# A change to a kernel

A Trainium2 kernel in Tile for eight cores. Each change is traced through the code before it is run; then its result is given, and at the end why.

## The inputs

From the reference program:

~~~python
kernel_name = 'mk_macaron_d1_jaxref_r8_d86179'
~~~

The reference program's inputs, by name, type and shape, before any split over the cores:

~~~text
L0_attn_x: bfloat16 [2, 1024, 128]
L0_attn_W_kv_down: bfloat16 [128, 128]
L0_attn_W_k_up: bfloat16 [128, 128]
L0_attn_W_v_up: bfloat16 [128, 128]
L0_attn_W_q: bfloat16 [128, 128]
L0_attn_W_q_rope: bfloat16 [128, 32]
L0_attn_W_k_rope: bfloat16 [128, 32]
L0_attn_W_o: bfloat16 [128, 128]
L0_ffn_gate_weight: bfloat16 [32, 128]
L0_ffn_gate_up_proj: bfloat16 [32, 192, 128]
L0_ffn_down_proj: bfloat16 [32, 128, 96]
~~~

## The kernel

This version passes the check below. Parts that the changes do not touch are left out, as marked.

~~~python
import numpy as np
import ml_dtypes
import concourse.bass as bass
from concourse import mybir
BF = mybir.dt.bfloat16
F = mybir.dt.float32
I32 = mybir.dt.int32
H = mybir.dt.float16
ACT = mybir.ActivationFunctionType
OP = mybir.AluOpType
AX = mybir.AxisListType
GROUPS = [list(range(8))]
P = 128
SCALE = 1.0 / float(np.sqrt(40.0))
BIG = -30000.0
SAFE = 60.0
# ... lines 17 to 20 left out
def _tables():
# ... lines 22 to 24 left out
    pcf = np.zeros((8, P, 264), np.float32)
    pcb = np.zeros((8, P, P), np.float32)
    il = np.arange(16)
# ... lines 28 to 55 left out
def ln(nc, wk, x, xn, epst, mhalf):
    st = wk.tile([P, 6], F, name="ln_st")
# ... lines 58 to 64 left out
def load(tc, s, ins, cp):
    nc = tc.nc
    pcf_h, pcb_h, cb_h = [nc.inline_tensor(a, name=n) for a, n in zip(_tables(), ("t_pcf", "t_pcb", "t_cb"))]
    s.xb = cp.tile([P, 2, P], BF, name="xb")
    s.cb = cp.tile([P, 276], BF, name="cb")
    s.pcf = cp.tile([P, 264], F, name="pcf")
# ... lines 71 to 76 left out
    s.wq = cp.tile([P, P], BF, name="wq")
    s.wqr = cp.tile([P, 32], BF, name="wqr")
    s.wop = cp.tile([P, 4, P], BF, name="wop")
    gu = ins["L0_ffn_gate_up_proj"]
    for g, eng in enumerate((nc.scalar, nc.sync)):
        eng.dma_start(out=s.wg[:, g, :, :], in_=gu[:, g * 96:(g + 1) * 96, :].rearrange("e (kj s) d -> e kj s d", s=3))
    pid = nc.sync.partition_id()
    nc.sync.dma_start(out=s.xb[:], in_=ins["L0_attn_x"].rearrange("b (i c) d -> i b c d", c=8)[:, :, bass.ds(pid, 1), :])
    s.warm = cp.tile([P, 1], F, name="warm")
# ... lines 86 to 108 left out
    s.idb = s.idt[:]
    s.onesb = s.one[:]
    s.ub = s.cb[:, 0:128]
# ... lines 112 to 114 left out
def load_late(tc, ins, s):
    wo = ins["L0_attn_W_o"].rearrange("(g h r) d -> h r g d", h=4, r=8)
    for h in range(4):
        tc.nc.sync.dma_start(out=s.wop[h * 32:h * 32 + 8, :, :], in_=wo[h])
def bcast(tc, dst, src, pat, view=None, stream=None):
    with tc.collective(replica_groups=GROUPS, shared_outs=[dst], sems=1, stream=stream) as cc:
        (recv,) = cc.sems
        n = cc.remote_dma_broadcast_einops(dst if view is None else view, src, remote_sem=recv, repeat=pat)
        cc.wait_inc(recv, n, acquire=[dst])
def route_local(nc, s, wk, ps, xnt32, mask, em, rec):
    pl = ps.tile([P, 32], F, tag="misc", name="pl")
# ... lines 126 to 129 left out
    sm = wk.tile([P, 1], F, name="sm")
# ... lines 131 to 145 left out
def route_global(nc, s, wk, ps, mall, b, em, wexp):
    pp = ps.tile([P, 32], F, tag="misc", name="pp")
    seq = [(s.lm[:, r, :], mall(r, b)) for r in range(8)]
    if b:
        seq += [(s.onesb, mall(r, 0)) for r in range(8)]
    for k, (a, m) in enumerate(seq):
        nc.tensor.matmul(pp[:], lhsT=a, rhs=m, start=(k == 0), stop=(k == len(seq) - 1))
    wkx = wk.tile([P, 32, 4], H, name="wkx")
    nc.vector.scalar_tensor_tensor(out=wkx[:], in0=pp[:, :, None].to_broadcast([P, 32, 4]), scalar=127.5, in1=em[:, :, None].to_broadcast([P, 32, 4]), op0=OP.is_lt, op1=OP.mult)
    pe = ps.tile([P, P], F, tag="misc", name="pe")
    nc.tensor.matmul(pe[:], lhsT=wkx[:].rearrange("p e k -> p (e k)"), rhs=s.idb, start=True, stop=True)
    nc.scalar.copy(out=wexp, in_=pe[:])
def chunk_w(s, gu, j):
    return s.wt[:].rearrange("p r f -> p (r f)")[:, bass.ds(gu * 24 + j, P, step=48)]
def general(tc, s, outs):
    nc = tc.nc
    with tc.sbuf_pool(name="g_c", bufs=1) as gp, tc.sbuf_pool(name="g_w", bufs=2) as wk, tc.psum_pool(name="g_ps", bufs=2) as ps:
        xt = gp.tile([P, 2, P], F, name="g_x")
        nc.vector.tensor_copy(out=xt[:], in_=s.xb[:])
        def lnt(b, xnt, xnt32=None):
            xn = wk.tile([P, P], F, name="g_xn")
            ln(nc, wk, xt[:, b, :], xn[:], None, s.mhalf[:])
            pt = ps.tile([P, P], F, tag="misc", name="g_pt")
# ... lines 169 to 172 left out
        def moe():
            mask = gp.tile([P, 2, 32], BF, name="g_mask")
            mall = gp.tile([P, 8, 2, 32], BF, name="g_mall")
            em = gp.tile([P, 2, 32], F, name="g_em")
            rec = gp.tile([P, 2], F, name="g_rec")
# ... lines 178 to 183 left out
            for b in range(2):
                wexp = wk.tile([P, P], H, name="g_wexp")
                route_global(nc, s, wk, ps, lambda r, bb: mall[:, r, bb, :], b, em[:, b, :], wexp[:])
                hw = wk.tile([P, 24, P], BF, name="g_hw")
                for j in range(24):
                    pgu = ps.tile([P, 2, P], F, tag="misc", name="g_pgu")
# ... lines 190 to 195 left out
                    nc.vector.tensor_mul(hw[:, j, :], h[:], wexp[:])
                po = ps.tile([P, P], F, tag="misc", name="g_po")
                for j in range(24):
                    nc.tensor.matmul(po[:], lhsT=hw[:, j, :], rhs=chunk_d(s, j), start=(j == 0), stop=(j == 23))
                nc.vector.scalar_tensor_tensor(out=xt[:, b, :], in0=po[:], scalar=rec[:, b:b + 1], in1=xt[:, b, :], op0=OP.mult, op1=OP.add)
        def attn():
# ... lines 202 to 204 left out
            nc.vector.reduce_sum(out=cv[:], in_=s.pcf[:, 256:264], axis=AX.X)
            nc.vector.tensor_scalar(out=iv[:], in0=iv[:], scalar1=cv[:], scalar2=-3.0e37, op0=OP.is_gt, op1=OP.mult)
            kl = gp.tile([P, 2, 2, P], H, name="g_kl")
            ql = gp.tile([P, 2, 2, P], H, name="g_ql")
            vl = gp.tile([P, 2, P], H, name="g_vl")
            ka = gp.tile([P, 8, 2, 2, P], H, name="g_ka")
            va = gp.tile([P, 8, 2, P], H, name="g_va")
            for b in range(2):
                xnt = wk.tile([P, P], H, name="g_xa")
                lnt(b, xnt[:])
                for base, dst in ((0, kl), (3, ql)):
                    pk = ps.tile([P, 3, P], F, tag="misc", name="g_pk")
                    for a in range(3):
                        nc.tensor.matmul(pk[:, a, :], lhsT=s.wkq[:, base + a, :], rhs=xnt[:], start=(a == 0), stop=(a == 2), skip_group_check=True)
                    ms = wk.tile([P, P], F, name="g_ms")
                    nk = wk.tile([P, 2, P], F, name="g_nk")
                    nc.vector.tensor_mul(ms[:], pk[:, 2, :], s.pcf[:, 128:256])
                    nc.vector.tensor_mul(nk[:], pk[:, 0:2, :], s.pcf[:, None, 0:128].to_broadcast([P, 2, P]))
                    nc.vector.tensor_add(dst[:, b], nk[:], ms[:, None, :].to_broadcast([P, 2, P]))
                pv = ps.tile([P, P], F, tag="misc", name="g_pv")
                nc.tensor.matmul(pv[:], lhsT=xnt[:], rhs=s.wv[:], start=True, stop=True)
                nc.scalar.copy(out=vl[:, b, :], in_=pv[:])
            bcast(tc, ka[:].rearrange("p r b a t -> p r (b a t)"), kl[:].rearrange("p b a t -> p (b a t)"), "R p f -> S p R f")
            bcast(tc, va[:].rearrange("p r b t -> p r (b t)"), vl[:].rearrange("p b t -> p (b t)"), "R p f -> S p R f")
            for b in range(2):
                at = wk.tile([P, 16, 32], BF, name="g_at")
                nc.vector.memset(at[:], 0.0)
                for h in range(16):
                    g, h4 = h // 4, h % 4
                    a, r0 = g // 2, (g % 2) * 64
                    qh = wk.tile([P, P], H, name="g_qh")
                    nc.vector.tensor_mul(qh[r0:r0 + 64], ql[r0:r0 + 64, b, a, :], s.mq[r0:r0 + 64, h4:h4 + 1].to_broadcast([64, P]))
                    sc = wk.tile([P, 8, P], F, name="g_sc")
                    for c4 in range(2):
                        pq = ps.tile([P, 4, P], F, tag="misc", name="g_pq")
                        nc.tensor.matmul(pq[:], lhsT=qh[r0:r0 + 64], rhs=ka[r0:r0 + 64, c4 * 4:c4 * 4 + 4, b, a, :], start=True, stop=True)
# ... lines 241 to 250 stand in the diff
                    wt = wk.tile([P, 8, P], BF, name="g_wt")
                    nc.vector.tensor_copy(out=wt[:], in_=pw[:])
                    po = ps.tile([P, 8], F, tag="misc", name="g_pav")
                    for c in range(8):
                        nc.tensor.matmul(po[:], lhsT=wt[:, c, :], rhs=va[:, c, b, h * 8:h * 8 + 8], start=(c == 0), stop=(c == 7))
                    nc.vector.reciprocal(out=sm[:], in_=sm[:])
                    nc.vector.tensor_scalar(out=at[:, h, 0:8], in0=po[:], scalar1=sm[:], scalar2=None, op0=OP.mult)
                pa = ps.tile([P, 4, P], BF, tag="misc", name="g_pa")
                for g in range(4):
                    nc.tensor.transpose(pa[:, g, :], at[:, 4 * g:4 * g + 4, :].rearrange("p a b -> p (a b)"), s.idb)
                att = wk.tile([P, 4, P], BF, name="g_att")
                nc.vector.tensor_copy(out=att[:], in_=pa[:])
                po2 = ps.tile([P, P], F, tag="misc", name="g_po2")
                for g in range(4):
# ... lines 265 to 269 left out
        for b in range(2):
            fb = wk.tile([P, P], BF, name="g_fb")
            fa = gp.tile([P, 8, P], BF, name=f"g_fa{b}")
            nc.vector.tensor_copy(out=fb[:], in_=xt[:, b, :])
            bcast(tc, fa[:], fb[:], "R p d -> S p R d")
            nc.sync.dma_start(out=outs[0][b].rearrange("(i c) d -> i c d", c=8), in_=fa[:])
def route_local(nc, s, wk, ps, xnt32, mask, em, rec):
    fin = route_mask(nc, s, wk, ps, xnt32, mask)
    fin(em, rec)
def route_mask(nc, s, wk, ps, xnt32, mask):
    pl = ps.tile([P, 32], F, tag="misc", name="pl")
    nc.tensor.matmul(pl[:], lhsT=xnt32, rhs=s.gt[:], start=True, stop=True)
    m8 = wk.tile([P, 8], F, name="m8")
    lg = wk.tile([P, 32], F, name="lg")
    rep = wk.tile([P, 32], F, name="rep")
    nc.vector.max(out=m8[:], in_=pl[:])
    nc.vector.tensor_copy(out=lg[:], in_=pl[:])
    nc.vector.match_replace(out=rep[:], in_to_replace=m8[:], in_values=lg[:], imm_value=-3.0e38)
    nc.vector.tensor_tensor(out=mask, in0=rep[:], in1=lg[:], op=OP.not_equal)
    def fin(em, rec):
        nm = wk.tile([P, 1], F, name="nm")
        th = wk.tile([P, 32], F, name="th")
        td = wk.tile([P, 32], F, name="td")
        sm = wk.tile([P, 1], F, name="sm")
        nc.vector.tensor_scalar(out=nm[:], in0=m8[:, 0:1], scalar1=-0.5, scalar2=None, op0=OP.mult)
        nc.scalar.activation(out=th[:], in_=lg[:], func=ACT.Tanh, scale=0.5, bias=nm[:])
        nc.vector.tensor_scalar(out=td[:], in0=th[:], scalar1=-1.0, scalar2=1.0, op0=OP.mult, op1=OP.add)
        nc.vector.reciprocal(out=td[:], in_=td[:])
# ... lines 298 to 310 stand in the diff
    nc.vector.scalar_tensor_tensor(out=wkx[:], in0=pp[:, :, None].to_broadcast([P, 32, 4]), scalar=127.5, in1=em[:, :, None].to_broadcast([P, 32, 4]), op0=OP.is_lt, op1=OP.mult)
    pe = ps.tile([P, P], F, tag="misc", name="pe")
    nc.tensor.matmul(pe[:], lhsT=wkx[:].rearrange("p e k -> p (e k)"), rhs=s.idb, start=True, stop=True)
    nc.scalar.copy(out=wexp, in_=pe[:])
def chunk_w(s, gu, j):
    return s.wt[j // 8][:].rearrange("p r f -> p (r f)")[:, bass.ds(gu * 8 + j % 8, P, step=16)]
# ... lines 317 to 329 stand in the diff
    nc.vector.tensor_mul(mq[:], m, cs[:, 1, :])
    nc.vector.tensor_mul(nq[:], n, cs[:, 0:1, :].to_broadcast([P, 2, P]))
    nc.vector.tensor_add(out, nq[:], mq[:, None, :].to_broadcast([P, 2, P]))
class Attention:
    def __init__(self, nc, tc, s, cp, wk, ps, cc, b, sems):
        self.nc, self.tc, self.s, self.wk, self.ps, self.cc, self.b = nc, tc, s, wk, ps, cc, b
        self.kl = cp.tile([P, 2, P], H, name=f"kl{b}")
        self.vl = cp.tile([P, P], H, name=f"vl{b}")
        self.ql = cp.tile([P, 2, P], H, name=f"ql{b}")
        self.qblk = cp.tile([P, 2, 4, P], H, name=f"qblk{b}")
# ... lines 340 to 348 stand in the diff
        for a in range(2):
            for kbs in ((0,), (1, 7), (2, 6), (3, 5)):
                self.tiles.append([(kb, a) for kb in kbs])
        self.tiles.append([(4, 0), (4, 1)])
        self.av = None
        self.live = {}
    def dsts(self):
        return [t[:] for t in (*self.kall, self.vall, self.sall)]
    def kview(self, a):
        return self.kl[:, a, :].rearrange("p (il kb) -> p kb il", kb=8)
    def send_k(self, a):
        gather(self.cc, self.sems[a], self.kall[a][:], self.kl[:, a, :], "R p f -> S p R f")
# ... lines 361 to 375 stand in the diff
            self.nc.vector.tensor_mul(self.qblk[:, a].rearrange("p h (x t) -> p h x t", t=32), self.ql[:, a, :].rearrange("p (x t) -> p x t", t=32)[:, None].to_broadcast([P, 4, 4, 32]),
# ... lines 377 to 386 stand in the diff
    def scores(self, n):
        nc, s = self.nc, self.s
        sc = self.ps.tile([P, 2, 512], F, tag="sc", name="sc", bufs=2)
        wt = self.wk.tile([P, 2, 512], BF, name="wt", bufs=3)
        lay, off = [], 0
        for kb, a in self.tiles[n]:
            nq = P - 16 * kb
            lay.append((kb, a, off, nq))
            off += 4 * nq
        for k, (kb, a, off, nq) in enumerate(lay):
            for gp in range(2):
                r = slice(64 * gp, 64 * gp + 64)
                o = sc[:, gp, off:off + 4 * nq].rearrange("p (h q) -> p h q", h=4)
                nc.tensor.matmul(o, lhsT=self.kall[a][:].rearrange("p r f -> p (r f)")[r, bass.ds(kb, P, step=8)], rhs=self.qblk[r, a, :, 16 * kb:P], start=(k == 0), stop=False, skip_group_check=True, tile_position=(64 * gp, 0))
        for k, (kb, a, off, nq) in enumerate(lay):
            for gp in range(2):
                r = slice(64 * gp, 64 * gp + 64)
                o = sc[:, gp, off:off + 4 * nq].rearrange("p (h q) -> p h q", h=4)
                nc.tensor.matmul(o[:, :, 0:16], lhsT=s.pcb[r, :], rhs=s.mrhs[r, None, :].to_broadcast([64, 4, 16]), start=False, stop=(k == len(lay) - 1), skip_group_check=True, tile_position=(64 * gp, 0))
        nc.scalar.activation(out=wt[:], in_=sc[:], func=ACT.Exp, scale=self.sct[:])
        self.live[n] = (wt, lay)
    def values(self, n):
        nc = self.nc
        wt, lay = self.live.pop(n)
        if self.av is None:
            self.av = self.ps.tile([P, 4, P], F, tag="av", name=f"av{self.b}", bufs=2)
        for k, (kb, a, off, nq) in enumerate(lay):
            for gp in range(2):
                g = 2 * a + gp
                for h in range(4):
                    nc.tensor.matmul(self.av[32 * h:32 * h + 32, g, 16 * kb:P], lhsT=self.vaug[:, kb, 4 * g + h, :], rhs=wt[:, gp, off + h * nq:off + (h + 1) * nq],
                                     start=(n == 0 and k == 0 and gp == 0), stop=(n == len(self.tiles) - 1 and k == len(lay) - 1 and gp == 1), skip_group_check=True, tile_position=(0, 32 * h))
    def finish(self, xin, xout):
        nc, s, wk = self.nc, self.s, self.wk
        t1 = wk.tile([P, 16, 32], F, name="t1")
        nc.vector.transpose(out=t1[:].rearrange("p a b -> p (a b)"), in_=self.av[:].rearrange("p a b -> p (a b)"))
        rc = wk.tile([P, 16], F, name="rc")
        nc.vector.reciprocal(out=rc[:], in_=t1[:, :, 8])
        nc.vector.tensor_mul(s.apad[:, :, 0:8], t1[:, :, 0:8], rc[:, :, None].to_broadcast([P, 16, 8]))
        at = wk.tile([P, 512], H, name="at")
        nc.vector.transpose(out=at[:], in_=s.apad[:].rearrange("p a b -> p (a b)"))
        po = self.ps.tile([P, P], F, tag="misc", name="pwo")
        for g in range(4):
            nc.tensor.matmul(po[:], lhsT=at[:, g * P:(g + 1) * P], rhs=s.wop[:, g, :], start=(g == 0), stop=(g == 3))
        nc.vector.tensor_add(xout, po[:], xin)
class Moe:
    def __init__(self, nc, s, cp, wk, ps, tag):
        self.nc, self.s, self.wk, self.ps = nc, s, wk, ps
        self.h = cp.tile([P, 24, P], H, name="h" + tag)
        self.hw = cp.tile([P, 24, P], H, name="hw" + tag)
        self.wexp = cp.tile([P, P], H, name="wexp" + tag)
        self.em = cp.tile([P, 32], F, name="em" + tag)
        self.rec = cp.tile([P, 1], F, name="rec" + tag)
        self.tag = tag
    def hidden(self, q, xnt, act=False):
        nc = self.nc
        pg = self.ps.tile([P, 2, 4, P], F, tag="sc", name="sc_gu", bufs=2)
        for gu in range(2):
            for j in range(4):
                nc.tensor.matmul(pg[:, gu, j, :], lhsT=chunk_w(self.s, gu, 4 * q + j), rhs=xnt, start=(j == 0), stop=(j == 3), skip_group_check=True)
        if act:
            sg = self.wk.tile([P, 4, P], H, name="sgh")
            uu = self.wk.tile([P, 4, P], H, name="uuh")
            nc.scalar.activation(out=sg[:], in_=pg[:, 0], func=ACT.Silu)
            nc.scalar.copy(out=uu[:], in_=pg[:, 1])
            nc.vector.tensor_mul(self.h[:, 4 * q:4 * q + 4, :], uu[:], sg[:])
        else:
# ... lines 454 to 461 stand in the diff
        for j in range(4 * q, 4 * q + 4):
            self.nc.tensor.matmul(self.po[:], lhsT=self.hw[:, j, :], rhs=chunk_d(self.s, j), start=(j == 0), stop=(j == 23))
    def add(self, xin, xout):
        self.nc.vector.scalar_tensor_tensor(out=xout, in0=self.po[:], scalar=self.rec[:], in1=xin, op0=OP.mult, op1=OP.add)
def gather(cc, sem, dst, src, pat, view=None):
    n = cc.remote_dma_broadcast_einops(dst if view is None else view, src, remote_sem=sem, repeat=pat)
    cc.wait_inc(sem, n, acquire=[dst])
def fast(tc, s, ins, outs, cp, wk, ps):
    nc = tc.nc
    s.apad = cp.tile([P, 16, 32], H, name="apad")
    x1 = cp.tile([P, P], F, name="x1")
    x2 = cp.tile([P, P], F, name="x2")
    fb = [cp.tile([P, P], BF, name=f"fb{b}") for b in range(2)]
    fa = [cp.tile([P, 8, P], BF, name=f"fa{b}") for b in range(2)]
    s.wt = [cp.tile([P, 8, 256], BF, name=f"wt{k}") for k in range(3)]
    wtl = cp.tile([P, 3, 16, 2, 8], BF, name="wtl")
# ... lines 478 to 488 stand in the diff
    def stats(x, tag):
        st = wk.tile([P, 6], F, name="ln_st")
        mv = cp.tile([P, 2], F, name="mv_" + tag)
        nc.vector.bn_stats(out=st[:], in_=x)
        nc.vector.bn_aggr(out=mv[:], in_=st[:])
        return mv
    def rstd(mv, tag):
        rs = cp.tile([P, 1], F, name="rs_" + tag)
        nc.gpsimd.tensor_scalar(out=rs[:], in0=mv[:, 1:2], scalar1=EPS, scalar2=None, op0=OP.add)
        nc.gpsimd.tensor_tensor(out=rs[:], in0=rs[:], in1=s.mhalf[:], op=OP.pow)
        return rs
    def norm(x, mv, rs):
        xn = wk.tile([P, P], F, name="xn")
        nc.vector.tensor_scalar(out=xn[:], in0=x, scalar1=mv[:, 0:1], scalar2=rs[:], op0=OP.subtract, op1=OP.mult)
        return xn
    def flip(xn):
        pt = ps.tile([P, P], F, tag="misc", name="ptx")
        nc.tensor.transpose(pt[:], xn[:], s.cf[:])
        return pt
    def f16(pt, tag, copy):
        xnt = cp.tile([P, P], H, name="xnt_" + tag)
        copy(out=xnt[:], in_=pt[:])
        return xnt
    def f32(pt, tag):
        x32 = cp.tile([P, P], F, name="x32_" + tag)
        nc.vector.tensor_copy(out=x32[:], in_=pt[:])
        return x32
    def emit(b, sem):
        gather(cc, sem, fa[b][:], fb[b][:], "R p d -> S p R d")
        nc.sync.dma_start(out=outs[0][b].rearrange("(i c) d -> i c d", c=8), in_=fa[b][:])
    a1 = Attention(nc, tc, s, cp, wk, ps, None, 1, None)
    a0 = Attention(nc, tc, s, cp, wk, ps, None, 0, None)
    shared = [t[:] for t in (*s.wt, s.dt, *mall, *fa)] + a1.dsts() + a0.dsts()
    dtl = nc.dram_tensor("down_t", [P, 3, P], BF)
    with tc.collective(replica_groups=GROUPS, shared_outs=shared, sems=16) as cc, tc.manual_schedule():
        S = list(cc.sems)
        a1.cc = a0.cc = cc
        a1.sems, a0.sems = S[8:12], S[12:16]
        load(tc, s, ins, cp)
# ... lines 528 to 592 stand in the diff
                nc.tensor.matmul(pk[:, a, :], lhsT=s.wkq[:, a, :], rhs=xnt, start=(a == 0), stop=False, skip_group_check=True)
            nc.tensor.matmul(pk[:, 3, :], lhsT=xnt, rhs=s.wv[:], start=False, stop=True, skip_group_check=True)
            return pk
        def queries(xnt):
            pq = ps.tile([P, 3, P], F, tag="misc", name="pq")
            for a in range(3):
                nc.tensor.matmul(pq[:, a, :], lhsT=s.wkq[:, 3 + a, :], rhs=xnt, start=(a == 0), stop=(a == 2), skip_group_check=True)
# ... lines 600 to 656 stand in the diff
        a1.values(3)
        a1.scores(5)
# ... lines 659 to 741 stand in the diff
~~~

## The check

Each version is built for the chip and then run in the instruction-level simulator with its race detector on. The run must end, and the outputs must be finite and agree with the reference within bounds. A version can fail by a data race, a semaphore race, a deadlock, NaN or inf, wrong values, a read of memory that it has not written, or a refusal by the build. The simulator fills memory that was never written with NaN and refuses most reads of bytes that still belong to an earlier tile. Tile gives a tile its slot at its first write; tiles of one tag take their slots in the order in which the code first writes them, while other ready work may be reordered; a deadlock over slots is found when the kernel is built.

## Change 1, to the kernel above

~~~diff
--- before.py
+++ after.py
@@ -241,10 +241,10 @@
                         nc.vector.tensor_add(sc[:, c4 * 4:c4 * 4 + 4, :], pq[:], iv[:, c4 * 4:c4 * 4 + 4, :])
                     mx = wk.tile([P, 1], F, name="g_mx")
                     nc.vector.tensor_reduce(out=mx[:], in_=sc[:], axis=AX.XY, op=OP.max)
-                    nc.vector.tensor_scalar(out=mx[:], in0=mx[:], scalar1=-SCALE, scalar2=None, op0=OP.mult)
+                    nc.vector.tensor_scalar(out=mx[:], in0=mx[:], scalar1=-1.0, scalar2=None, op0=OP.mult)
                     w = wk.tile([P, 8, P], BF, name="g_w")
                     sm = wk.tile([P, 1], F, name="g_sm")
-                    nc.scalar.activation(out=w[:], in_=sc[:], func=ACT.Exp, scale=SCALE, bias=mx[:], accum_out=sm[:])
+                    nc.scalar.activation(out=w[:], in_=sc[:], func=ACT.Exp, scale=1.0, bias=mx[:], accum_out=sm[:])
                     pw = ps.tile([P, 8, P], BF, tag="misc", name="g_pw")
                     for c in range(8):
                         nc.tensor.transpose(pw[:, c, :], w[:, c, :], s.idb)
@@ -298,13 +298,15 @@
         nc.vector.scalar_tensor_tensor(out=td[:], in0=th[:], scalar=1.0, in1=td[:], op0=OP.add, op1=OP.mult)
         nc.vector.scalar_tensor_tensor(out=em, in0=td[:], scalar=1.0, in1=mask, op0=OP.mult, op1=OP.mult, accum_out=sm[:])
         nc.vector.reciprocal(out=rec, in_=sm[:])
-        nc.vector.tensor_scalar(out=rec, in0=rec, scalar1=0.5, scalar2=None, op0=OP.mult)
     return fin
 def route_global(nc, s, wk, ps, mall, b, em, wexp):
     pp = ps.tile([P, 32], F, tag="misc", name="pp")
-    seq = [(s.lm[:, r, :], mall(r, b)) for r in range(8)]
+    ms = wk.tile([P, 8, 32], BF, name="msel")
+    nc.vector.tensor_mul(ms[:], mall(slice(0, 8), b), s.ltx[:])
+    seq = [(s.ub, mall(r, b)) for r in range(8)]
     if b:
         seq += [(s.onesb, mall(r, 0)) for r in range(8)]
+    seq += [(s.idb, ms[:, r, :]) for r in range(8)]
     for k, (a, m) in enumerate(seq):
         nc.tensor.matmul(pp[:], lhsT=a, rhs=m, start=(k == 0), stop=(k == len(seq) - 1))
     wkx = wk.tile([P, 32, 4], H, name="wkx")
@@ -317,13 +319,12 @@
 def chunk_d(s, j):
     return s.dt[:, (j % 8) * 3 + j // 8, :]
 def rope_k(nc, wk, cs, n, m, out):
-    eng = nc.vector
     ms = wk.tile([P, P], H, name="ms")
     nk = wk.tile([P, 2, P], H, name="nk")
-    eng.tensor_mul(ms[:], m, cs[:, 1, :])
-    eng.tensor_mul(nk[:], n, cs[:, 0:1, :].to_broadcast([P, 2, P]))
+    nc.vector.tensor_mul(ms[:], m, cs[:, 1, :])
+    nc.vector.tensor_mul(nk[:], n, cs[:, 0:1, :].to_broadcast([P, 2, P]))
     for a in range(2):
-        eng.tensor_add(out(a), nk[:, a, :].rearrange("p (kb il) -> p kb il", il=16), ms[:].rearrange("p (kb il) -> p kb il", il=16))
+        nc.vector.tensor_add(out(a), nk[:, a, :].rearrange("p (kb il) -> p kb il", il=16), ms[:].rearrange("p (kb il) -> p kb il", il=16))
 def rope_q(nc, wk, cs, n, m, out):
     mq = wk.tile([P, P], H, name="mq")
     nq = wk.tile([P, 2, P], H, name="nq")
@@ -340,9 +341,9 @@
         self.kall = [cp.tile([P, 8, P], H, name=f"kall{b}{a}") for a in range(2)]
         self.vall = cp.tile([P, 8, P], H, name=f"vall{b}")
         self.vaug = cp.tile([P, 8, 16, 32], H, name=f"vaug{b}")
-        self.st = cp.tile([P, 2], F, name=f"st{b}")
-        self.sall = cp.tile([P, 8, 2], F, name=f"sall{b}")
-        self.ok = cp.tile([P, 1], F, name=f"ok{b}")
+        self.st = cp.tile([P, 4], F, name=f"st{b}")
+        self.sall = cp.tile([P, 8, 4], F, name=f"sall{b}")
+        self.smx = cp.tile([P, 4], F, name=f"smx{b}")
         self.sct = cp.tile([P, 1], F, name=f"sct{b}")
         self.sems = sems
         self.tiles = []
@@ -361,15 +362,16 @@
     def send_v(self):
         gather(self.cc, self.sems[2], self.vall[:], self.vl[:].rearrange_multi_partition("(kb il) d -> kb il d", il=16), "R kb il d -> S R il kb d",
                view=self.vall[:].rearrange_multi_partition("(r il) kb d -> r il kb d", il=16))
-    def square(self):
-        nc = self.nc
-        sq = self.wk.tile([P, 4, P], BF, name="sq")
-        nc.vector.tensor_mul(sq[:, 0:2, :], self.kl[:], self.kl[:])
-        nc.vector.tensor_mul(sq[:, 2:4, :], self.ql[:], self.ql[:])
+    def square(self, k):
+        if k == 0:
+            self.sq = self.wk.tile([P, 4, P], BF, name="sq")
+        src = (self.kl, self.ql)[k]
+        self.nc.gpsimd.tensor_mul(self.sq[:, 2 * k:2 * k + 2, :], src[:], src[:])
+    def norms(self):
         self.pn = self.ps.tile([P, 4, P], F, tag="misc", name="pn")
-        nc.tensor.matmul(self.pn[:], lhsT=self.s.onesb, rhs=sq[:], start=True, stop=True)
+        self.nc.tensor.matmul(self.pn[:], lhsT=self.s.onesb, rhs=self.sq[:], start=True, stop=True)
     def send_stats(self):
-        self.nc.vector.tensor_reduce(out=self.st[:], in_=self.pn[:].rearrange("p (k a) t -> p k a t", k=2), axis=AX.XY, op=OP.max)
+        self.nc.vector.tensor_reduce(out=self.st[:, 0:2], in_=self.pn[:].rearrange("p (k a) t -> p k a t", k=2), axis=AX.XY, op=OP.max)
         gather(self.cc, self.sems[3], self.sall[:], self.st[:], "R p f -> S p R f")
     def spread_q(self):
         for a in range(2):
@@ -377,10 +379,8 @@
                                       self.s.mqx.rearrange("p (h t) -> p h t", t=32)[:, :, None, :].to_broadcast([P, 4, 4, 32]))
     def bound(self):
         nc = self.nc
-        smx = self.wk.tile([P, 2], F, name="smx")
-        nc.vector.tensor_reduce(out=smx[:], in_=self.sall[:].rearrange("p r f -> p f r"), axis=AX.X, op=OP.max)
-        nc.vector.tensor_mul(self.ok[:], smx[:, 0:1], smx[:, 1:2])
-        nc.vector.tensor_scalar(out=self.sct[:], in0=self.ok[:], scalar1=SAFE * SAFE * 40.0, scalar2=SCALE, op0=OP.is_le, op1=OP.mult)
+        nc.vector.tensor_reduce(out=self.smx[:], in_=self.sall[:].rearrange("p r f -> p f r"), axis=AX.X, op=OP.max)
+        nc.vector.tensor_scalar(out=self.sct[:], in0=self.smx[:, 0:1], scalar1=self.smx[:, 1:2], scalar2=SAFE * SAFE, op0=OP.mult, op1=OP.is_le)
     def fill_v(self):
         for half in range(2):
             self.nc.gpsimd.tensor_copy(out=self.vaug[:, 4 * half:4 * half + 4, :, 0:8], in_=self.vall[:, 4 * half:4 * half + 4, :].rearrange("p k (h r) -> p k h r", r=8))
@@ -454,8 +454,8 @@
             sg = self.wk.tile([P, 4, P], F, name="sg")
             nc.scalar.activation(out=sg[:], in_=pg[:, 0], func=ACT.Silu)
             nc.vector.tensor_mul(self.h[:, 4 * q:4 * q + 4, :], pg[:, 1], sg[:])
-    def weigh(self, q):
-        self.nc.vector.tensor_mul(self.hw[:, 4 * q:4 * q + 4, :], self.h[:, 4 * q:4 * q + 4, :], self.wexp[:, None, :].to_broadcast([P, 4, P]))
+    def weigh(self, q, pool=False):
+        (self.nc.gpsimd if pool else self.nc.vector).tensor_mul(self.hw[:, 4 * q:4 * q + 4, :], self.h[:, 4 * q:4 * q + 4, :], self.wexp[:, None, :].to_broadcast([P, 4, P]))
     def down(self, q):
         if q == 0:
             self.po = self.ps.tile([P, P], F, tag="misc", name="po")
@@ -478,11 +478,11 @@
     s.dt = cp.tile([P, 24, P], BF, name="dt")
     dtp = cp.tile([P, 3, P], BF, name="dtp")
     s.gt = cp.tile([P, 32], F, name="gt")
-    s.lm = cp.tile([P, 8, P], BF, name="lm")
+    s.ltx = cp.tile([P, 8, 32], BF, name="ltx")
     s.wkq = cp.tile([P, 6, P], H, name="wkq")
     s.wv = cp.tile([P, P], H, name="wv")
-    mask = [cp.tile([P, 34], BF, name=f"mask{k}") for k in range(2)]
-    mall = [cp.tile([P, 8, 34], BF, name=f"mall{k}") for k in range(2)]
+    mask = [cp.tile([P, 32], BF, name=f"mask{k}") for k in range(2)]
+    mall = [cp.tile([P, 8, 32], BF, name=f"mall{k}") for k in range(2)]
     m1, m3 = (Moe(nc, s, cp, wk, ps, k) for k in "13")
     at = {}
     ones = float(np.array([0x3C003C00], np.uint32).view(np.float32)[0])
@@ -528,65 +528,63 @@
         nc.vector.memset(s.apad[:].rearrange("p a b -> p (a b)").bitcast(F), 0.0)
         nc.vector.memset(s.wkq[:, 2, :], 0.0)
         nc.vector.memset(s.wkq[:, 5, :], 0.0)
+        nc.vector.memset(a0.st[:, 2:4], 0.0)
         nc.gpsimd.memset(a1.vaug[:].rearrange("p a b c -> p (a b c)").bitcast(F), ones)
         def wflip(k, copy):
             pw = ps.tile([P, 2, 16, 8], BF, tag="misc", name="pw")
             for g in range(2):
                 nc.tensor.transpose(pw[:, g, :, :].rearrange("p a b -> p (a b)"), s.wg[:, g, k, :], s.idb)
             copy(out=wtl[:, k].rearrange("p e g j -> p g e j"), in_=pw[:])
+            gather(cc, S[k], s.wt[k][:], wtl[:, k].rearrange("p e g j -> p (e g j)"), "R p f -> S p R f")
         wflip(0, nc.vector.tensor_copy)
         mva = stats(s.xb[:, 0, :], "a")
-        gather(cc, S[0], s.wt[0][:], wtl[:, 0].rearrange("p e g j -> p (e g j)"), "R p f -> S p R f")
         rsa = rstd(mva, "a")
         wflip(1, nc.scalar.copy)
-        mvc = stats(s.xb[:, 1, :], "c")
-        gather(cc, S[1], s.wt[1][:], wtl[:, 1].rearrange("p e g j -> p (e g j)"), "R p f -> S p R f")
-        rsc = rstd(mvc, "c")
-        xa = norm(s.xb[:, 0, :], mva, rsa)
-        pt = flip(xa)
-        x32a = f32(pt, "a")
-        xnta = f16(pt, "a", nc.scalar.copy)
-        wflip(2, nc.vector.tensor_copy)
-        gather(cc, S[2], s.wt[2][:], wtl[:, 2].rearrange("p e g j -> p (e g j)"), "R p f -> S p R f")
+        wflip(2, nc.scalar.copy)
         pg = ps.tile([P, 32], BF, tag="misc", name="pg")
         nc.tensor.transpose(pg[:], s.gw[:], s.idb[0:32, 0:32])
         nc.scalar.copy(out=s.gt[:], in_=pg[:])
-        fin1 = route_mask(nc, s, wk, ps, x32a[:], mask[0][:, 0:32])
-        nc.gpsimd.memset(mask[0][:, 32:34], 0.0)
-        gather(cc, S[4], mall[0][:], mask[0][:], "R p e -> S p R e")
-        xc = norm(s.xb[:, 1, :], mvc, rsc)
+        mvc = stats(s.xb[:, 1, :], "c")
+        rsc = rstd(mvc, "c")
         dnv = s.dn[:].rearrange("p e f -> p (e f)")
         pd = ps.tile([P, 3, P], BF, tag="misc", name="pd")
         for k in range(3):
             nc.tensor.transpose(pd[:, k, :], dnv[:, bass.ds(k, P, step=3)], s.idb)
-        nc.scalar.copy(out=dtp[:], in_=pd[:])
-        nc.sync.dma_start(out=dtl[:, :, :], in_=dtp[:])
-        load_late(tc, ins, s)
-        fin1(m1.em[:], m1.rec[:])
+        nc.scalar.mul(out=dtp[:], in_=pd[:], mul=0.5)
         wdt = cp.tile([P, P], BF, name="wdt")
         pw = ps.tile([P, P], BF, tag="misc", name="pwd")
         nc.tensor.transpose(pw[:], s.wd[:], s.idb)
         nc.scalar.copy(out=wdt[:], in_=pw[:])
+        xa = norm(s.xb[:, 0, :], mva, rsa)
+        pt = flip(xa)
+        xnta = f16(pt, "a", nc.scalar.copy)
+        x32a = f32(pt, "a")
+        xc = norm(s.xb[:, 1, :], mvc, rsc)
+        nc.sync.dma_start(out=dtl[:, :, :], in_=dtp[:])
+        load_late(tc, ins, s)
+        fin1 = route_mask(nc, s, wk, ps, x32a[:], mask[0][:])
+        m1.hidden(0, xnta[:])
+        nc.gpsimd.tensor_copy(out=s.ltx[:], in_=s.pcf[:, 256:264, None].to_broadcast([P, 8, 32]))
+        gather(cc, S[4], mall[0][:], mask[0][:], "R p e -> S p R e")
         pc = flip(xc)
         xntc = f16(pc, "c", nc.scalar.copy)
         pf = ps.tile([P, 288], F, tag="misc", name="pf")
         nc.tensor.matmul(pf[:], lhsT=wdt[:], rhs=s.up[:], start=True, stop=True)
         kv = s.wkq[:].rearrange("p a (c r) -> p a c r", r=64)
-        m1.hidden(0, xnta[:])
+        nc.gpsimd.tensor_scalar(out=kv[:, 3:5, :, 0:32], in0=s.wq[:].rearrange("p (a c r) -> p a c r", a=2, c=2), scalar1=SCALE, scalar2=None, op0=OP.mult)
+        for a in range(2):
+            nc.gpsimd.tensor_scalar(out=kv[:, 3 + a, :, 32:64], in0=s.wqr[:, None, :].to_broadcast([P, 2, 32]), scalar1=SCALE, scalar2=None, op0=OP.mult)
+        nc.gpsimd.tensor_scalar(out=kv[:, 5, :, 32:48], in0=s.wqr[:, None, 16:32].to_broadcast([P, 2, 16]), scalar1=-SCALE, scalar2=None, op0=OP.mult)
+        nc.gpsimd.tensor_scalar(out=kv[:, 5, :, 48:64], in0=s.wqr[:, None, 0:16].to_broadcast([P, 2, 16]), scalar1=SCALE, scalar2=None, op0=OP.mult)
+        cs = s.pcf[:, 0:256].rearrange("p (k t) -> p k t", k=2)
+        cs16 = cp.tile([P, 2, P], H, name="cs16")
+        nc.gpsimd.tensor_copy(out=cs16[:], in_=cs)
         nc.scalar.copy(out=kv[:, 0:2, :, 0:32], in_=pf[:, 0:128].rearrange("p (a c r) -> p a c r", a=2, c=2))
         nc.scalar.copy(out=kv[:, 0:2, :, 32:64], in_=pf[:, None, None, 256:288].to_broadcast([P, 2, 2, 32]))
         nc.vector.tensor_scalar(out=kv[:, 2, :, 32:48], in0=pf[:, None, 272:288].to_broadcast([P, 2, 16]), scalar1=-1.0, scalar2=None, op0=OP.mult)
         nc.vector.tensor_copy(out=kv[:, 2, :, 48:64], in_=pf[:, None, 256:272].to_broadcast([P, 2, 16]))
         nc.vector.tensor_copy(out=s.wv[:], in_=pf[:, 128:256])
-        nc.gpsimd.tensor_copy(out=kv[:, 3:5, :, 0:32], in_=s.wq[:].rearrange("p (a c r) -> p a c r", a=2, c=2))
-        for a in range(2):
-            nc.gpsimd.tensor_copy(out=kv[:, 3 + a, :, 32:64], in_=s.wqr[:, None, :].to_broadcast([P, 2, 32]))
-        nc.gpsimd.tensor_scalar(out=kv[:, 5, :, 32:48], in0=s.wqr[:, None, 16:32].to_broadcast([P, 2, 16]), scalar1=-1.0, scalar2=None, op0=OP.mult)
-        nc.gpsimd.tensor_copy(out=kv[:, 5, :, 48:64], in_=s.wqr[:, None, 0:16].to_broadcast([P, 2, 16]))
-        gather(cc, S[3], s.dt[:], dtl[:, :, :].rearrange("(q j) k d -> q (j k) d", j=8), "R q a d -> S R q a d", view=s.dt[:].rearrange_multi_partition("(r q) a d -> r q a d", q=16))
-        cs = s.pcf[:, 0:256].rearrange("p (k t) -> p k t", k=2)
-        cs16 = cp.tile([P, 2, P], H, name="cs16")
-        nc.gpsimd.tensor_copy(out=cs16[:], in_=cs)
+        fin1(m1.em[:], m1.rec[:])
         def keys(xnt):
             pk = ps.tile([P, 4, P], F, tag="misc", name="pk")
             for a in range(3):
@@ -600,57 +598,68 @@
             return pq
         m1.hidden(1, xnta[:])
         pk = keys(xntc[:])
-        pk16 = cp.tile([P, 4, P], H, name="pk16")
-        nc.scalar.copy(out=pk16[:], in_=pk[:])
+        pk16 = cp.tile([P, 3, P], H, name="pk16")
+        nc.scalar.copy(out=pk16[:], in_=pk[:, 0:3, :])
+        nc.scalar.copy(out=a1.vl[:], in_=pk[:, 3, :])
         pq = queries(xntc[:])
         pq16 = cp.tile([P, 3, P], H, name="pq16")
         nc.scalar.copy(out=pq16[:], in_=pq[:])
-        nc.gpsimd.tensor_copy(out=a1.vl[:], in_=pk16[:, 3, :])
-        a1.send_v()
         rope_k(nc, wk, cs16, pk16[:, 0:2, :], pk16[:, 2, :], a1.kview)
+        gather(cc, S[3], s.dt[:], dtl[:, :, :].rearrange("(q j) k d -> q (j k) d", j=8), "R q a d -> S R q a d", view=s.dt[:].rearrange_multi_partition("(r q) a d -> r q a d", q=16))
         a1.send_k(0)
         a1.send_k(1)
-        m1.hidden(2, xnta[:])
+        a1.send_v()
+        a1.square(0)
+        m1.hidden(2, xnta[:], act=True)
         rope_q(nc, wk, cs16, pq16[:, 0:2, :], pq16[:, 2, :], a1.ql[:])
-        a1.square()
+        a1.square(1)
+        nc.vector.tensor_reduce(out=a1.st[:, 2:4], in_=wtl[:].rearrange("p s e g j -> p g (s e) j"), axis=AX.XY, op=OP.max, apply_absolute_value=True)
         m1.hidden(3, xnta[:])
+        a1.norms()
         a1.send_stats()
-        for r in range(8):
-            nc.vector.scalar_tensor_tensor(out=s.lm[:, r, :], in0=s.idb, scalar=s.pcf[:, 256 + r:257 + r], in1=s.ub, op0=OP.mult, op1=OP.add)
+        route_global(nc, s, wk, ps, lambda r, _: mall[0][:, r, :], 0, m1.em[:], m1.wexp[:])
         m1.hidden(4, xnta[:], act=True)
-        route_global(nc, s, wk, ps, lambda r, _: mall[0][:, r, 0:32], 0, m1.em[:], m1.wexp[:])
-        m1.hidden(5, xnta[:], act=True)
+        m1.weigh(0)
+        m1.weigh(1, pool=True)
+        m1.hidden(5, xnta[:])
+        nc.scalar.activation(out=s.warm[:], in_=s.warm[:], func=ACT.Exp)
         a1.spread_q()
+        m1.weigh(2)
+        m1.weigh(3, pool=True)
+        m1.weigh(4)
+        m1.weigh(5)
+        a1.bound()
+        for q in range(4):
+            m1.down(q)
+        a1.scores(0)
+        m1.down(4)
+        m1.down(5)
+        a1.scores(1)
         a1.fill_v()
-        for q in range(6):
-            m1.weigh(q)
-        a1.bound()
-        a1.scores(0)
-        a1.scores(1)
-        for q in range(6):
-            m1.down(q)
         m1.add(s.xb[:, 0, :], x1[:])
         mvd = stats(x1[:], "d")
         rsd = rstd(mvd, "d")
         nc.gpsimd.memset(a0.vaug[:].rearrange("p a b c -> p (a b c)").bitcast(F), ones)
         a1.values(0)
         a1.scores(2)
-        a1.values(1)
         xd = norm(x1[:], mvd, rsd)
         pt = flip(xd)
         xntd = f16(pt, "d", nc.vector.tensor_copy)
-        a1.scores(3)
+        a1.values(1)
         pk = keys(xntd[:])
         pq = queries(xntd[:])
-        a1.values(2)
-        nc.vector.tensor_copy(out=a0.vl[:], in_=pk[:, 3, :])
+        nc.scalar.copy(out=a0.vl[:], in_=pk[:, 3, :])
+        a1.scores(3)
+        rope_k(nc, wk, cs, pk[:, 0:2, :], pk[:, 2, :], a0.kview)
         a0.send_v()
-        rope_k(nc, wk, cs, pk[:, 0:2, :], pk[:, 2, :], a0.kview)
         a0.send_k(0)
         a0.send_k(1)
+        a0.square(0)
+        a1.values(2)
+        rope_q(nc, wk, cs, pq[:, 0:2, :], pq[:, 2, :], a0.ql[:])
+        nc.vector.tensor_mul(a0.sq[:, 2:4, :], a0.ql[:], a0.ql[:])
+        a0.norms()
         a1.scores(4)
-        rope_q(nc, wk, cs, pq[:, 0:2, :], pq[:, 2, :], a0.ql[:])
-        a0.square()
         a0.send_stats()
         a0.spread_q()
         a0.fill_v()
@@ -659,83 +668,84 @@
         a1.values(4)
         a1.scores(6)
         a1.values(5)
+        a1.scores(7)
+        a1.values(6)
+        a1.scores(8)
         a0.bound()
         a0.scores(0)
-        a1.values(6)
+        a1.values(7)
         a0.scores(1)
+        a1.values(8)
+        mn = cp.tile([P, 4], F, name="mn")
+        fine0 = cp.tile([P, 1], F, name="fine0")
+        fine = cp.tile([P, 1], I32, name="fine")
+        wsq = cp.tile([P, 2], F, name="wsq")
+        ones32 = cp.tile([P, P], F, name="ones32")
+        def filled(k):
+            pc = ps.tile([P, 32], F, tag="misc", name="pc")
+            for r in range(8):
+                nc.tensor.matmul(pc[:], lhsT=s.onesb, rhs=mall[k][:, r, :], start=(r == 0), stop=(r == 7))
+            nc.vector.tensor_reduce(out=mn[:, k:k + 1], in_=pc[:], axis=AX.X, op=OP.min)
+        nc.gpsimd.memset(ones32[:], 1.0)
         for n in range(9):
             a0.values(n)
             if n < 7:
                 a0.scores(n + 2)
-            elif n == 7:
-                a1.scores(7)
-        nc.vector.tensor_reduce(out=mask[1][:, 32:34], in_=wtl[:].rearrange("p s e g j -> p g (s e) j"), axis=AX.XY, op=OP.max, apply_absolute_value=True)
+            if n == 1:
+                a1.finish(s.xb[:, 1, :], fb[1][:])
+                emit(1, S[7])
+            if n == 3:
+                filled(0)
+                nc.vector.tensor_mul(wsq[:], a1.smx[:, 2:4], a1.smx[:, 2:4])
+            if n == 5:
+                pw2 = ps.tile([P, 2], F, tag="misc", name="pw2")
+                nc.tensor.matmul(pw2[:], lhsT=ones32[:], rhs=wsq[:], start=True, stop=True)
+                nc.vector.tensor_copy(out=wsq[:], in_=pw2[:])
+                nc.vector.tensor_mul(mn[:, 2:3], a0.sct[:], a1.sct[:])
+                nc.vector.tensor_scalar(out=mn[:, 3:4], in0=wsq[:, 0:1], scalar1=wsq[:, 1:2], scalar2=(60000.0 / 128.0) ** 2, op0=OP.mult, op1=OP.is_le)
+                nc.vector.tensor_mul(mn[:, 2:3], mn[:, 2:3], mn[:, 3:4])
+                nc.vector.scalar_tensor_tensor(out=fine0[:], in0=mn[:, 0:1], scalar=127.5, in1=mn[:, 2:3], op0=OP.is_ge, op1=OP.mult)
+        nc.scalar.activation(out=s.warm[:], in_=s.warm[:], func=ACT.Silu)
         a0.finish(x1[:], x2[:])
         mve = stats(x2[:], "e")
         rse = rstd(mve, "e")
-        a1.scores(8)
-        a1.values(7)
-        a1.values(8)
         xe = norm(x2[:], mve, rse)
         pt = flip(xe)
         xnte = f16(pt, "e", nc.scalar.copy)
         x32e = f32(pt, "e")
-        fin3 = route_mask(nc, s, wk, ps, x32e[:], mask[1][:, 0:32])
+        fin3 = route_mask(nc, s, wk, ps, x32e[:], mask[1][:])
         gather(cc, S[5], mall[1][:], mask[1][:], "R p e -> S p R e")
         m3.hidden(0, xnte[:])
+        m3.hidden(1, xnte[:], act=True)
         fin3(m3.em[:], m3.rec[:])
-        a1.finish(s.xb[:, 1, :], fb[1][:])
-        emit(1, S[7])
-        m3.hidden(1, xnte[:])
-        m3.hidden(2, xnte[:], act=True)
-        m3.hidden(3, xnte[:])
-        route_global(nc, s, wk, ps, lambda r, _: mall[1][:, r, 0:32], 0, m3.em[:], m3.wexp[:])
+        m3.hidden(2, xnte[:])
+        route_global(nc, s, wk, ps, lambda r, _: mall[1][:, r, :], 0, m3.em[:], m3.wexp[:])
+        m3.hidden(3, xnte[:], act=True)
         m3.weigh(0)
+        m3.weigh(1, pool=True)
+        filled(1)
+        m3.weigh(2)
+        m3.hidden(4, xnte[:], act=True)
         m3.down(0)
-        m3.hidden(4, xnte[:], act=True)
-        m3.weigh(1)
-        m3.weigh(2)
         m3.down(1)
         m3.down(2)
+        m3.weigh(3)
+        nc.vector.tensor_scalar(out=fine[:], in0=mn[:, 1:2], scalar1=127.5, scalar2=fine0[:], op0=OP.is_ge, op1=OP.mult)
         m3.hidden(5, xnte[:])
-        m3.weigh(3)
+        m3.down(3)
         m3.weigh(4)
-        m3.down(3)
         m3.weigh(5)
         m3.down(4)
         m3.down(5)
         m3.add(x2[:], fb[0][:])
         emit(0, S[6])
-        mn = cp.tile([P, 4], F, name="mn")
-        bad = cp.tile([P, 1], I32, name="bad")
-        for k in range(2):
-            pc = ps.tile([P, 32], F, tag="misc", name="pc")
-            for r in range(8):
-                nc.tensor.matmul(pc[:], lhsT=s.onesb, rhs=mall[k][:, r, 0:32], start=(r == 0), stop=(r == 7))
-            nc.vector.tensor_reduce(out=mn[:, k:k + 1], in_=pc[:], axis=AX.X, op=OP.min)
-        wm = cp.tile([P, 2], F, name="wm")
-        wsq = cp.tile([P, 2], F, name="wsq")
-        nc.vector.tensor_reduce(out=wm[:], in_=mall[1][:, :, 32:34].rearrange("p r k -> p k r"), axis=AX.X, op=OP.max)
-        nc.vector.tensor_mul(wsq[:], wm[:], wm[:])
-        pw2 = ps.tile([P, 2], F, tag="misc", name="pw2")
-        ones32 = cp.tile([P, P], F, name="ones32")
-        nc.gpsimd.memset(ones32[:], 1.0)
-        nc.tensor.matmul(pw2[:], lhsT=ones32[:], rhs=wsq[:], start=True, stop=True)
-        nc.vector.tensor_copy(out=wsq[:], in_=pw2[:])
-        nc.vector.tensor_tensor(out=mn[:, 0:1], in0=mn[:, 0:1], in1=mn[:, 1:2], op=OP.min)
-        nc.vector.tensor_mul(mn[:, 1:2], wsq[:, 0:1], wsq[:, 1:2])
-        nc.vector.tensor_tensor(out=mn[:, 2:3], in0=a0.ok[:], in1=a1.ok[:], op=OP.max)
-        nc.vector.tensor_scalar(out=mn[:, 0:1], in0=mn[:, 0:1], scalar1=127.5, scalar2=None, op0=OP.is_ge)
-        nc.vector.scalar_tensor_tensor(out=mn[:, 0:1], in0=mn[:, 1:2], scalar=(60000.0 / 128.0) ** 2, in1=mn[:, 0:1], op0=OP.is_le, op1=OP.mult)
-        nc.vector.scalar_tensor_tensor(out=mn[:, 0:1], in0=mn[:, 2:3], scalar=SAFE * SAFE * 40.0, in1=mn[:, 0:1], op0=OP.is_le, op1=OP.mult)
-        nc.vector.tensor_scalar(out=bad[:], in0=mn[:, 0:1], scalar1=0.5, scalar2=None, op0=OP.is_lt)
-    return bad
+    return fine
 def kernel(tc, ins, outs):
     nc = tc.nc
     with tc.sbuf_pool(name="cp", bufs=1) as cp:
         with tc.sbuf_pool(name="wk", bufs=2) as wk, tc.psum_pool(name="ps", bufs=2) as ps:
             s = S()
-            bad = fast(tc, s, ins, outs, cp, wk, ps)
-        flag = nc.values_load(bad[0:1, 0:1], min_val=0, max_val=1)
-        with tc.If(flag > 0):
+            fine = fast(tc, s, ins, outs, cp, wk, ps)
+        flag = nc.values_load(fine[0:1, 0:1], min_val=0, max_val=1)
+        with tc.If(flag < 1):
             general(tc, s, outs)
~~~

### Trace

1. Inventory in diff order.
 - general softmax: the two factors `-SCALE` and `scale=SCALE` become -1.0 and 1.0.
 - `fin`: the 0.5 on `rec` goes.
 - `route_global`: eight `s.lm` matmuls become eight with `s.ub` plus eight with `s.idb` on a new `wk` tile `msel`.
 - `rope_k`: only the alias `eng` goes.
 - Attention: `st`, `sall`, `smx` widen to 4 columns, `ok` goes; `square` splits into `square(k)` on gpsimd and `norms`; `bound` is rewritten.
 - `weigh` gains `pool`.
 - Tiles: `lm` becomes `ltx` [P,8,32]; `mask` and `mall` go from 34 to 32 columns.
 - Main body: reordered gathers, routing, hidden, scores and values; `dtp` scaled by 0.5; query weights scaled by SCALE; checks moved into the a0 loop and the m3 section; `bad` becomes `fine`.

2. Does SCALE still enter each score exactly once? Query slots 3, 4 and 5 of `s.wkq` are all written with SCALE or -SCALE: `kv[:, 3:5, :, 0:32]`, `kv[:, 3 + a, :, 32:64]`, `kv[:, 5, :, 32:48]` and `48:64`. The remainder of slot 5 stays zero from `memset(s.wkq[:, 5, :], 0.0)`. `general` builds `ql` from base 3, so its exp with scale 1.0 matches. In the fast path `sct` is now 0 or 1, with q already scaled. The guard was k²q² <= SAFE²·40; scaled q² is q²/40, giving `SAFE * SAFE`. BIG is -30000 and is now multiplied by 1 instead of 0.158; exp of it is zero either way. Scaled once in both paths.

3. Is the macaron half kept? `nc.scalar.mul(out=dtp[:], in_=pd[:], mul=0.5)` halves the down weights exactly in bf16; these reach `s.dt` through `dtl` and S[3]. `rec` loses 0.5 in `fin`, shared by m1, m3 and `general` through `route_local`. `chunk_d` reads `s.dt` in both paths, so one half is lost and one gained.

4. Is the routing count equal? Old lhsT was idb·pcf[256+r] + ub, contracted with mall(r). New: ub with mall(r), plus idb with `mall * ltx`, where `ltx[p,r,e] = pcf[p,256+r]`. The old column was a per-partition scalar on the contracted partition k, and `ms` scales row k by the same value; equal. With b=0 k runs 0..15, start at 0, stop at 15; with b=1, 24 matmuls. `mall(slice(0, 8), b)` gives `mall[0][:, 0:8, :]` = [P,8,32] in fast and `mall[:, 0:8, b, :]` in general, both matching `s.ltx`. `ltx` is written by gpsimd before the mask gather and lies in `cp`, so `general` still finds it. No printed line still reads `s.lm`.

5. Are all four columns of `st` written before `gather(... self.sall[:], self.st[:] ...)`? For a1: columns 0:2 in `send_stats`, 2:4 by the reduce over `wtl` before `norms`. All three `wflip` calls precede it, so `wtl` is full; its view merges s stride 256 and e stride 16 (16·16=256), legal, out [P,2]. For a0: `memset(a0.st[:, 2:4], 0.0)`. The reduce in `bound` is [P,4,8] to [P,4]. `a1.smx[:, 2:4]`, read at n==3, was written by `a1.bound()` long before.

6. Do the removed columns 32:34 leave a reader? `mask[k][:]` is now fully written by `route_mask`; `filled` and both lambdas use whole `mall` rows. None left.

7. PSUM `misc`, two slots. The order runs pw0, pw1, pw2, pg, pd, pwd, pt, pl, pc, pf, pk, pq, pn, pp, pe, po. It is enough that each tile's reader set ends before the second-next first write. pd is read by `scalar.mul` before pt; pt by `xnta` and `x32a`, before pc; pk by two scalar copies, before pn needs its slot; pn by the reduce in `send_stats`, before pe. None of those readers needs a later misc tile. m1.po: between `down(0)` and `add` only `scores` run, on tag `sc`. m3.po: `filled(1)` and `route_global` lie before `m3.down(0)`. In a0, pk and pq hold both slots; `rope_k` and the `a0.vl` copy free pk before `a0.norms` writes pn. In the loop, pwo (n=1), pc (n=3) and pw2 (n=5) are each read at once. No circle.

8. `wt`, bufs=3, and `sc`, bufs=2. At the pinch: after `a1.values(6)`, `a1.scores(8)` leaves 7 and 8 live; `a0.scores(0)` makes three; `a1.values(7)` frees one before `a0.scores(1)`. Loop n=0: values(0) precedes scores(2). n=6 writes tile 8, and n=7,8 drain. Each `sc` is freed by its own exp, or by hidden's reads. `av` holds a1 and a0 in its two slots. The printed order never asks for a fourth `wt`.

9. Do wk tiles outlive their slot? `xa` and `xc` use both `xn` slots, and `xd` comes after both flips. `self.sq` for a1 and a0 are two generations. `lg` and `m8` of `fin1` survive until `route_mask` for m3 at the earliest. Safe.

10. Engine legality. gpsimd gets `square`, `weigh(pool=True)`, the scaled weights and `ltx`: all operands are SBUF tiles, as the Trainium skill's PSUM page requires, since GpSimd cannot touch PSUM. `a1.vl` now comes by `nc.scalar.copy` from PSUM, legal. `fine` uses an immediate and an fp32 [P,1] pointer scalar; the skill's VectorE page allows a [P,1] scalar operand, and only two pointer scalars must share a dtype. `bound` likewise mixes one pointer and one immediate.

11. Order of producers. `square(0)` needs `kl`, written by `rope_k`; `square(1)` needs `ql`, after `rope_q`; `norms` follows both. `cs16` is copied before `rope_k`. `weigh(0)` follows `route_global`, which writes `wexp`; `weigh(5)` follows `hidden(5)`. `fill_v` precedes `a1.values(0)`. `spread_q` and `bound` precede `scores(0)`. `fin1` gives `em` before `route_global`. Cross-engine waits are Tile's.

12. Semaphores: S[0..2] in wflip, S[3] dt, S[4], S[5] masks, S[6], S[7] emits, 8..15 attention. Each is used once. Sources `wtl`, `dtl`, `mask`, `st` and `vl` are not rewritten after their gather. Across cores, `hidden(0)` on PE needs S[0] only, which needs no peer's later work, so at that wait no core waits on itself through another.

13. Flag: `fine0` is filled(0) count >= 127.5 times both `sct` and the weight test; `mn[:, 0:4]` are each written before reading. `fine` multiplies in `mn[:, 1:2]`. `flag < 1` enters `general` exactly where `bad` was 1. All terms come from gathered data or matmuls with ones, so cores agree. a1's `finish` at n==1 uses `s.apad`; a0's later use is ordered by tile tracking.

14. `s.warm` is read and written by the added Exp and Silu activations; its first write lies in left-out lines 86 to 108. Its result feeds nothing printed. SBUF: `lm` 2048 bytes gives way to `ltx` 512 and `msel` 1024 over two slots; no growth of note.

15. Weighing: no fault is found. The riskiest new access is `a1.smx[:, 2:4]` feeding the weight test from `st[:, 2:4]`; the reduce over `wtl` before `a1.norms()` closes it. The unseen first write of `s.warm` remains a small doubt. The forecast is a pass.

Verdict before the run: it passes the check (chance of passing: 84 in 100).

### Result

The version passed the check.

## Why change 1 passed

A near version read memory that it had not written, or went out of bounds:

~~~text
concourse.bass_interp.WorkerFailure: Worker process crashed during simulation: 1 (exit code 1), 2 (exit code 1), 3 (exit code 1), 6 (exit code 1), 7 (exit code 1), 8 (exit code 1)
Worker 1 raised RuntimeError: Attempt to read data for sbuf tensor st0_154 (id: 57) accessed memory that's partially uninitialized
(The other workers' errors are in this exception's `raised`, and on stderr.)
~~~

From that version to this one:

~~~diff
--- before.py
+++ after.py
@@ -529,4 +529,5 @@
         nc.vector.memset(s.wkq[:, 2, :], 0.0)
         nc.vector.memset(s.wkq[:, 5, :], 0.0)
+        nc.vector.memset(a0.st[:, 2:4], 0.0)
         nc.gpsimd.memset(a1.vaug[:].rearrange("p a b c -> p (a b c)").bitcast(F), ones)
         def wflip(k, copy):
~~~

The easiest place to break was the widened statistics tile. `self.st` grew to `[P, 4]`, while `send_stats` now writes only `self.st[:, 0:2]` and then sends the whole tile with `gather(self.cc, self.sems[3], self.sall[:], self.st[:], "R p f -> S p R f")`. Both Attention objects run that method, so columns 2 and 3 of each `st` need another writer.

For a1 it is the reduce `out=a1.st[:, 2:4]` over `wtl`, issued before `a1.norms()`. For a0 no such reduce exists; only `nc.vector.memset(a0.st[:, 2:4], 0.0)`, ahead of the first `wflip`, fills them.

The near version differs by exactly that memset. Its message names `st0_154`, the tile created as `name=f"st{b}"` with b = 0, as partially uninitialized: two of the four columns had been written. The message does not name the reading instruction; it is likely the gather of `a0.send_stats()`, the first printed reader of the whole tile. The rule is the checker's, stated under "The check" and seen in the message: a version can fail by a read of memory that it has not written. Zeros are harmless, because the weight test reads `a1.smx[:, 2:4]`, and `a0.bound()`, though it reduces all four columns, takes only columns 0 and 1 into `sct`.

On a chip. No chip run of this version is shown, and a pass in the simulator leaves that open.

The trace in hindsight. The forecast was right. Step 5 decided it: it asked who writes all four columns of `st`, and closed a0 with the memset that the near version lacks. Step 7 is false where it says that "only `scores` run" between `down(0)` and `add`: `down(1)` to `down(5)` and `a1.fill_v()` run there too. None of them takes a new `misc` tile, so its conclusion stands. Step 4 is false where it says "No printed line still reads `s.lm`": the first `route_global` in the file keeps `seq = [(s.lm[:, r, :], mall(r, b)) for r in range(8)]`. The later definition of the same name, which the diff changes, replaces it, so that line never runs. The pass settles the doubt about `s.warm` for the simulator; step 14 rested there on left-out lines. Step 12's claim that each semaphore is used once covers printed uses, and the left-out lines of `load` were not seen.

To carry over. When a tile is widened but its old writer is narrowed to a slice, find for every object of the class a writer of the remaining columns before the first read of the whole tile.
